# A change to a kernel

A Trainium2 kernel in raw Bass. Each change is traced through the code before it is run; then its result is given, and at the end why.

## The inputs

From the reference program:

~~~python
kernel_name = 'mk_lm_tower_d2_tok_ids256_r4_1a3ced'
~~~

The reference program's inputs, by name, type and shape:

~~~text
x: int32 [8, 512]
L0_tok_emb_byte: float32 [64, 64]
L0_tok_hash_tables: float32 [4, 1024, 64]
L0_tok_Wq: float32 [64, 64]
L0_tok_bq: float32 [64]
L0_tok_conv_w: float32 [64, 1, 4]
L0_tok_conv_b: float32 [64]
L0_tok_Win: float32 [132, 128]
L0_tok_b_in: float32 [128]
L0_tok_Wg: float32 [128, 32]
L0_tok_bg: float32 [32]
L0_tok_Wi: float32 [128, 32]
L0_tok_bi: float32 [32]
L0_tok_Wo: float32 [32, 128]
L0_tok_bo: float32 [128]
L0_tok_ln_g: float32 [128]
L0_tok_ln_b: float32 [128]
L0_tok_mlp_w: float32 [3, 128, 128]
L0_tok_mlp_b: float32 [3, 128]
L0_tok_Wout: float32 [128, 64]
L0_tok_bout: float32 [64]
L0_attn_Wq: float32 [64, 64]
L0_attn_bq: float32 [64]
L0_attn_Wk: float32 [64, 64]
L0_attn_bk: float32 [64]
L0_attn_Wv: float32 [64, 64]
L0_attn_bv: float32 [64]
L0_attn_Wo: float32 [64, 64]
L0_attn_bo: float32 [64]
L0_attn_shift_logits: float32 [4, 4]
L0_attn_alibi_slope: float32 [4]
L0_ffn_W1: float32 [64, 256]
L0_ffn_b1: float32 [256]
L0_ffn_Wg: float32 [256, 8]
L0_ffn_bg: float32 [8]
L0_ffn_Wd: float32 [8, 256, 64]
L0_ffn_bd: float32 [8, 64]
L1_attn_Wqkv: float32 [64, 1536]
L1_attn_bqkv: float32 [1536]
L1_attn_W0: float32 [512, 64]
L1_attn_b0: float32 [64]
L1_ffn_Wq_pk: float32 [64, 512]
L1_ffn_pk_keys: float32 [2, 64, 8, 32]
L1_ffn_Wq: float32 [64, 512]
L1_ffn_keys_table: float32 [32768, 64]
L1_ffn_values_table: float32 [32768, 64]
L1_ffn_Wo: float32 [512, 64]
~~~

## The kernel

This version passes the check below. Parts that the changes do not touch are left out, as marked.

~~~python
from contextlib import ExitStack
import concourse.bass as bass
from concourse import mybir
F32 = mybir.dt.float32
BF16 = mybir.dt.bfloat16
I32 = mybir.dt.int32
U32 = mybir.dt.uint32
ALU = mybir.AluOpType
ACT = mybir.ActivationFunctionType
AX = mybir.AxisListType
P = 128
D = 64
B, T = 8, 512
NTOK = B * T
TT = T // P
EPS = 1e-5
class Steps:
    def __init__(self, eng, sem):
        self.eng, self.sem, self.n = eng, sem, 0
    def did(self, ins):
        ins.then_inc(self.sem, 1)
        self.n += 1
        return self.n
    def wait(self, n=None):
        self.eng.wait_ge(self.sem, self.n if n is None else n)
    def restart(self):
        self.wait()
        self.eng.sem_clear(self.sem)
        self.n = 0
def held(eng, sem, value, passed):
    eng.wait_ge(sem, value)
    eng.sem_inc(passed, 1)
def bc(ap, axis, n):
    a = ap.unsqueeze(axis)
    shape = list(a.shape)
    shape[axis] = n
    return a.broadcast_to(shape)
# ... lines 38 to 44 left out
def ln_apply(dve, s, xn, x, moments, std):
    s.did(dve.reciprocal(std[:, :], std[:, :]))
    s.wait()
    for t in range(TT):
        ins = dve.tensor_scalar(xn[:, t, :], x[:, t, :], moments[:, t, 0:1], std[:, t:t + 1], ALU.subtract, ALU.mult)
# ... lines 50 to 58 left out
E_TOK, H_TOK, S_TOK, KC, NM, NR = 64, 128, 32, 4, 4, 3
VOCAB, BASE, HASH_MOD = 64, 257, 1024
WINDOWS, MATCH_OFFSETS = (2, 4, 8, 16), (1, 2, 4, 8)
NW, WMAX, CHUNK = len(WINDOWS), 16, 32
# ... lines 63 to 81 left out
def tower_tok(nc, w, x, xpad, h_out):
    with ExitStack() as ctx:
# ... lines 84 to 88 left out
        def sem(name):
            sems.append(ctx.enter_context(nc.semaphore("tok_" + name)))
            return sems[-1]
# ... lines 92 to 116 left out
        ident = sb("ident", [P, P])
# ... lines 118 to 131 left out
        loaded, gp_made, dve_made, pe_made = sem("loaded"), sem("gp_made"), sem("dve_made"), sem("pe_made")
        windows_loaded = sem("windows_loaded")
# ... lines 134 to 142 left out
        with nc.Block() as block:
# ... lines 144 to 152 left out
            def _(pool):
                pool.iota(vocab_id_i[:, :], [[0, 1]], base=0, channel_multiplier=1).then_inc(gp_made, 1)
                pool.iota(table_base[:, :], [[HASH_MOD, NW]], base=0, channel_multiplier=0).then_inc(gp_made, 1)
                pool.memset(ident[:, :], 0.0).then_inc(gp_made, 1)
# ... lines 157 to 212 left out
        rows = [sb(f"rows{b}", [P, TT, NW, E_TOK]) for b in R]
# ... lines 214 to 242 left out
        chars_in = [sem(f"chars_in{b}") for b in R]
        rows_in = [nc.alloc_semaphore(f"tok_rows_in{b}") for b in R]
        stored = [sem(f"stored{b}") for b in R]
# ... lines 246 to 248 left out
        S = {n: sem(n) for n in names.split()}
        dve_steps, pool_passed, pe_passed = sem("dve_steps"), sem("pool_passed"), sem("pe_passed")
        with nc.Block() as block:
# ... lines 252 to 278 left out
            def _(pool):
                pool.sem_inc(S["rows_used"], 2)
                with pool.Fori(0, B // 2) as i:
                    for b in R:
                        pool.wait_ge(S["rows_used"], 2 * i + b + 1)
# ... lines 284 to 291 left out
            def _(dve):
# ... lines 293 to 301 left out
                with dve.Fori(0, B // 2) as i:
# ... lines 303 to 311 left out
                    for b in R:
                        dve.wait_ge(S["q_ready"], n[b])
# ... lines 314 to 320 left out
                        dve.tensor_tensor(score[b][:, :, :], score[b][:, :, :], bc(smax[b][:, :], 2, NW), ALU.subtract).then_inc(S["scores_centred"], 1)
                    for b in R:
# ... lines 323 to 332 left out
                        dve.sem_inc(S["rows_used"], 1)
                        dve.tensor_reduce(feat[b][:, :, :], prod[b][:, :, :, :].rearrange("p t s e -> p t e s"), AX.X, ALU.add).then_inc(S["feat_ready"], 1)
                    for b in R:
# ... lines 336 to 339 left out
                        for k in range(1, KC):
                            s.wait()
                            ins = dve.scalar_tensor_tensor(conv[b][k % 2][:, :], featT[b][:, k:k + T], conv_w[:, k:k + 1], conv[b][(k + 1) % 2][:, :], ALU.mult, ALU.add)
                            if k < KC - 1:
                                s.did(ins)
                        ins.then_inc(S["conv_ready"], 1)
# ... lines 346 to 369 left out
                    for b in R:
# ... lines 371 to 375 left out
                        dve.tensor_scalar(hid[b][:, :], cen[b][:, :], ln_g[:, 0:1], ln_b[:, 0:1], ALU.mult, ALU.add).then_inc(S["hid_ready"], 1)
                    for l in range(NR):
                        for b in R:
                            dve.wait_ge(S["mlp_act"], 2 * NR * i + 2 * l + b + 1)
                            dve.tensor_tensor(hid[b][:, :], hid[b][:, :], hid_act[b][:, :], ALU.add).then_inc(S["mlp_ready"], 1)
# ... lines 381 to 388 left out
            def _(act):
                with act.Fori(0, B // 2) as i:
                    n = [2 * i + 1, 2 * i + 2]
                    for b in R:
                        act.wait_ge(S["scores_centred"], n[b])
                        act.activation(score_e[b][:, :, :], score[b][:, :, :], ACT.Exp, scale=float(E_TOK) ** -0.5).then_inc(S["exps_ready"], 1)
# ... lines 395 to 416 left out
            def _(pe):
                with pe.Fori(0, B // 2) as i:
                    n = [2 * i + 1, 2 * i + 2]
                    for b in R:
# ... lines 421 to 423 left out
                        mm.then_inc(S["q_ready"], 1)
# ... lines 425 to 468 left out
def shifted_attention(nc, w, h_in, h_out):
    with ExitStack() as ctx:
# ... lines 471 to 475 left out
        def sem(name):
            sems.append(ctx.enter_context(nc.semaphore("at0_" + name)))
            return sems[-1]
# ... lines 479 to 491 left out
        ident = sb("ident", [P, P])
# ... lines 493 to 497 left out
        loaded, gp_made, dve_made, act_made = sem("loaded"), sem("gp_made"), sem("dve_made"), sem("act_made")
# ... lines 499 to 527 left out
        ps_v = ps("ps_v", [P, T])
        x_in, x_used, stored = sem("x_in"), sem("x_used"), sem("stored")
# ... lines 530 to 532 left out
        S = {n: sem(n) for n in names.split()}
        dve_steps, gp_steps = sem("dve_steps"), sem("gp_steps")
        dve_passed, pe_passed, sp_passed = sem("dve_passed"), sem("pe_passed"), sem("sp_passed")
        LOADS = 16 * 10
        with nc.Block() as block:
# ... lines 538 to 546 left out
            def _(pool):
                pool.iota(dist_i[:, :], [[1, FB]], base=P - T, channel_multiplier=-1).then_inc(gp_made, 1)
                pool.memset(ident[:, :], 0.0).then_inc(gp_made, 1)
# ... lines 550 to 572 left out
            def _(dve):
# ... lines 574 to 599 left out
                dve.tensor_tensor(logits[:, :, :], logits[:, :, :], bc(lmax[:, :], 2, NSH), ALU.subtract).then_inc(dve_made, 1)
# ... lines 601 to 605 left out
                dve.tensor_tensor(logits[:, :, :], log_pi[:, :, :], bc(lmax[:, :], 2, NSH), ALU.mult).then_inc(dve_made, 1)
# ... lines 607 to 629 left out
        with nc.Block() as block:
# ... lines 631 to 637 left out
                def body(i, b, more):
                    if more:
                        load(i + 1, 1 - b)
                    held(sp, S["y_ready"], i + 1, sp_passed)
                    held(sp, stored, 16 * i + 32, sp_passed)
                    sp.dma_start(h_out[bass.ds(i * T, T), :].rearrange("(t p) d -> p t d", p=P), y[b][:, :, :]).then_inc(stored, 16)
# ... lines 644 to 646 left out
            def _(dve):
                dve.sem_clear(dve_steps)
# ... lines 649 to 662 left out
                def rests(k, m):
# ... lines 664 to 666 left out
                    dve.scalar_tensor_tensor(rest[m % 2][:, :], high[m % 2][:, :], less_high[m % 2][:, 0:1], ps_T[0:STACK, :],
                                             ALU.mult, ALU.add).then_inc(S["T_used"], 1)
                def stacks(k, b, m):
                    dst = kS[b][m // 2][:, PAD0:] if m % 2 else qS[b][m // 2][:, :]
                    dve.wait_ge(S["middle_ready"], 2 * HEADS0 * k + m + 1)
                    dve.scalar_tensor_tensor(dst, middle[m % 2][:, :], less_middle[m % 2][:, 0:1], rest[m % 2][:, :],
                                             ALU.mult, ALU.add).then_inc(S["parts_ready"], 1)
# ... lines 674 to 682 left out
                def body(i, b, more):
                    def maxima(u):
# ... lines 685 to 688 left out
                        for g in range(2):
                            held(dve, S["scores_ready"], 2 * UNITS * i + 2 * u + g + 1, dve_passed)
                            dve.tensor_tensor_reduce(att[k][:, 2 * g:2 * g + 2, :], ps_att[g][:, :, :], bias[:, h, 2 * g:2 * g + 2, off:off + T], 1.0, -3.0e38,
                                                     ALU.add, ALU.max, rowmax[k][:, g:g + 1]).then_inc(S["scores_used"], 1)
                        dve.wait_ge(S["scores_used"], 2 * UNITS * i + 2 * u + 2)
                        dve.tensor_reduce(negmax[k][:, :], rowmax[k][:, :], AX.X, ALU.max, negate=True).then_inc(S["max_ready"], 1)
# ... lines 695 to 726 left out
                    dve.sem_inc(S["y_ready"], 1)
# ... lines 728 to 730 left out
            def _(act):
# ... lines 732 to 734 left out
                def item(k, b, n):
                    act.wait_ge(S["T_ps"], use(k, n) + 1)
                    if n == TRANSPOSE:
                        act.activation(xnT[0:D, :], ps_T[0:D, :], ACT.Copy).then_inc(S["T_used"], 1)
                    elif n == VALUE:
                        act.activation(vT[:, PAD0:], ps_T[0:D, :], ACT.Copy).then_inc(S["T_used"], 1)
                    elif n < SUM:
                        act.activation(high[n % 2][:, :], ps_T[0:STACK, :], ACT.Copy).then_inc(S["high_ready"], 1)
                    else:
                        act.activation(vsum[b][:, :, :], ps_T[:, 0:TT * D].rearrange("p (t d) -> p t d", d=D), ACT.Copy).then_inc(S["T_used"], 1)
                def middles(k, m):
# ... lines 746 to 748 left out
                    act.activation(middle[m % 2][:, :], rest[m % 2][:, :], ACT.Copy).then_inc(S["middle_ready"], 1)
# ... lines 750 to 760 left out
                def body(i, b, more):
                    def exponentials(u):
                        act.wait_ge(S["max_ready"], UNITS * i + u + 1)
                        if u >= 2:
                            act.wait_ge(S["summed"], UNITS * i + u - 1)
                        act.activation(prob[u % 2][:, :, :], att[u % 2][:, :, :], ACT.Exp, bias=negmax[u % 2][:, 0:1],
                                       accum_out=total[u % 6][:, 0:1]).then_inc(S["probs_ready"], 1)
                    def transposed(u):
                        act.wait_ge(S["pT_ps"], UNITS * i + u + 1)
                        if u >= 2:
                            act.wait_ge(S["ctx_ps"], UNITS * i + u - 1)
                        act.activation(probT[u % 2][:, :, :], ps_pT[:, :].rearrange("p (t q) -> p t q", t=TT), ACT.Copy).then_inc(S["pT_ready"], 1)
                    for step in range(UNITS + 3):
                        if more and step == FIRST - 1:
                            root(i + 1)
                        if more and 0 <= step - FIRST < ITEMS:
                            step_of(i + 1, 1 - b, step - FIRST)
                        if step >= 3:
                            transposed(step - 3)
                        if step < UNITS:
                            exponentials(step)
                sequences(act, prepare, body)
            @block.gpsimd
            def _(pool):
                pool.sem_clear(gp_steps)
                s = Steps(pool, gp_steps)
                def summed_values(k, part):
# ... lines 788 to 792 left out
                    else:
                        s.wait()
                        pool.tensor_tensor(vsumT[0][:, :], vsumT[0][:, :], vsumT[1][:, :], ALU.add).then_inc(S["vsum_made"], 1)
# ... lines 796 to 799 left out
                def body(i, b, more):
                    for u in range(UNITS):
                        pool.wait_ge(S["probs_ready"], UNITS * i + u + 1)
                        if u >= 3:
                            pool.wait_ge(S["pT_ps"], UNITS * i + u - 2)
                        pool.tensor_tensor(psum_p[u % 3][:, :, :], prob[u % 2][:, 0:2, :], prob[u % 2][:, 2:4, :], ALU.add).then_inc(S["summed"], 1)
                        if more and 0 <= u - FIRST - 2 < 3:
                            summed_values(i + 1, u - FIRST - 2)
# ... lines 808 to 886 left out
PAIRS = HEADS1 // 2
ROWS3 = 3 * NTOK
BD_PARTS = 3
def experts_and_projection(nc, w, w1_, h_in, h_out, qkvT):
    with ExitStack() as ctx:
# ... lines 892 to 896 left out
        def sem(name):
            sems.append(ctx.enter_context(nc.semaphore("exp_" + name)))
            return sems[-1]
# ... lines 900 to 912 left out
        ident = sb("ident", [P, P])
# ... lines 914 to 930 left out
        rows = [sb(f"rows{f}", [P, T, 3]) for f in range(PAIRS)]
# ... lines 932 to 935 left out
        loaded, gp_made = sem("loaded"), sem("gp_made")
        stored = [sem(f"stored{f}") for f in range(PAIRS)]
        names = ("x_in x_used moments_ready std_ready xn_ready y_moments_ready y_std_ready yn_ready T_ps T_used hid_ps hid_ready "
                 "gates_exp y_ps y_used y_ready y_stored rows_ps rows_dve rows_act")
        S = {n: sem(n) for n in names.split()}
        dve_steps, dve_passed, pe_passed, sp_passed = sem("dve_steps"), sem("dve_passed"), sem("pe_passed"), sem("sp_passed")
        with nc.Block() as block:
# ... lines 943 to 955 left out
            def _(pool):
                pool.iota(expert_id_i[:, :], [[1, EXPERTS]], base=0, channel_multiplier=0).then_inc(gp_made, 1)
                pool.memset(ident[:, :], 0.0).then_inc(gp_made, 1)
# ... lines 959 to 1000 left out
        with nc.Block() as block:
            @block.sync
            def _(sp):
                for f in range(PAIRS):
                    sp.sem_inc(stored[f], 16)
                sp.sem_inc(S["y_stored"], 32)
                def load(k, b):
                    sp.dma_start(x[b][:, :, :], h_in[bass.ds(k * T, T), :].rearrange("(t p) d -> p t d", p=P)).then_inc(S["x_in"], 16)
                def store_rows(k, f):
                    held(sp, S["rows_act"], 8 * k + 2 * f + 4, sp_passed)
                    held(sp, S["rows_dve"], 4 * k + f + 2, sp_passed)
                    sp.dma_start(qkvT[f, :, bass.ds(k * 3 * T, 3 * T)], rows[f][:, :, :].rearrange("p t c -> p (t c)")).then_inc(stored[f], 16)
                def body(k, b, experts, more, project):
                    if more:
                        if project:
                            held(sp, S["x_used"], k, sp_passed)
                        held(sp, S["x_in"], 16 * k + 16, sp_passed)
                        load(k + 1, 1 - b)
                    if project:
                        store_rows(k - 1, 0)
                        store_rows(k - 1, 1)
                    if experts:
                        held(sp, S["y_ready"], k + 1, sp_passed)
                        held(sp, S["y_stored"], 16 * k + 32, sp_passed)
                        sp.dma_start(h_out[bass.ds(k * T, T), :].rearrange("(t p) d -> p t d", p=P), y[b][:, :, :]).then_inc(S["y_stored"], 16)
                    if project:
                        store_rows(k - 1, 2)
                        store_rows(k - 1, 3)
# ... lines 1029 to 1031 left out
                sp.wait_ge(S["y_stored"], 16 * (B + 2))
            @block.vector
            def _(dve):
# ... lines 1035 to 1045 left out
                def first():
                    dve.sem_clear(dve_steps)
# ... lines 1048 to 1051 left out
                def copy_rows(k, f):
                    dve.wait_ge(stored[f], 16 * k + 16)
                    dve.wait_ge(S["rows_ps"], 12 * k + 3 * f + 1)
                    dve.tensor_copy(rows[f][:, :, 0], ps_r[0][:, :]).then_inc(S["rows_dve"], 1)
                def route(k):
# ... lines 1057 to 1060 left out
                    dve.tensor_tensor(prob[:, :, :], g, bc(pmax[:, :], 2, EXPERTS), ALU.subtract).then_inc(S["T_used"], 1)
# ... lines 1062 to 1080 left out
                def weigh(k, b, t):
                    if t == 0:
                        dve.wait_ge(S["y_stored"], 16 * k + 16)
# ... lines 1084 to 1089 left out
                def body(k, b, experts, more, project):
                    if project:
                        transposed(use_projected(k), ynT)
                        copy_rows(k - 1, 0)
                        copy_rows(k - 1, 1)
                    if more:
                        moment(k + 1, 1 - b)
                        normalised(k + 1, 1 - b)
                    if experts:
                        route(k)
                        for t in range(TT):
                            weigh(k, b, t)
                    if more:
                        transposed(use_next(k), xnT[1 - b])
                    if experts:
                        s.wait()
                        s.did(dve.tensor_tensor(y[b][:, :, :], y[b][:, :, :], x[b][:, :, :], ALU.add))
                        s.wait()
                        dve.sem_inc(S["x_used"], 1)
                        dve.sem_inc(S["y_ready"], 1)
                        ln_moments(dve, s, y[b], stats[1], moments[1])
                        dve.sem_inc(S["y_moments_ready"], 1)
                    if project:
                        copy_rows(k - 1, 2)
                    if experts:
                        dve.wait_ge(S["y_std_ready"], k + 1)
                        ln_apply(dve, s, xn[1], y[b], moments[1], std[1]).then_inc(S["yn_ready"], 1)
                    if project:
                        copy_rows(k - 1, 3)
                    if experts:
                        s.restart()
                pipeline(dve, first, body)
            @block.scalar
            def _(act):
# ... lines 1124 to 1126 left out
                def copy_rows(k, f):
                    act.wait_ge(stored[f], 16 * k + 16)
                    for c in range(1, 3):
                        act.wait_ge(S["rows_ps"], 12 * k + 3 * f + c + 1)
                        act.activation(rows[f][:, :, c], ps_r[c][:, :], ACT.Copy).then_inc(S["rows_act"], 1)
                def body(k, b, experts, more, project):
                    if experts:
                        for c in range(HC0):
                            act.wait_ge(S["hid_ps"], HC0 * k + c + 1)
                            act.activation(hidT[b][:, c, :], ps_hid[c][:, :], ACT.Gelu).then_inc(S["hid_ready"], 1)
                    if project:
                        copy_rows(k - 1, 0)
                        copy_rows(k - 1, 1)
                    if more:
                        root(0, k + 1, S["moments_ready"], S["std_ready"])
                    if experts:
                        act.wait_ge(S["T_used"], use_gates(k) + 2)
                        act.activation(prob[:, :, :], prob[:, :, :], ACT.Exp).then_inc(S["gates_exp"], 1)
                    if project:
                        copy_rows(k - 1, 2)
                    if experts:
                        root(1, k, S["y_moments_ready"], S["y_std_ready"])
                    if project:
                        copy_rows(k - 1, 3)
# ... lines 1151 to 1168 left out
                def body(k, b, experts, more, project):
                    if experts:
                        pe.wait_ge(S["T_used"], 3 * k + 1 if project else 2)
                        for c in range(HC0):
                            pe.wait_ge(S["hid_ready"], HC0 * k + c + 1)
                            pe.matmul(ps_hid[c][:, :], w1[:, c * P:(c + 1) * P], xnT[b][:, :], start=True, stop=True).then_inc(S["hid_ps"], 1)
                    if project:
                        transposes(use_projected(k), S["yn_ready"], k, xn[1])
                        pe.wait_ge(S["T_used"], use_projected(k) + 2)
                        rows_of(k - 1, 0)
                        rows_of(k - 1, 1)
                    if experts:
                        pe.wait_ge(S["hid_ready"], HC0 * k + 2 * HC0)
                        pe.wait_ge(S["T_used"], use_gates(k) + 1)
                        for t in range(TT):
                            gates = ps_T[:, t * EXPERTS:(t + 1) * EXPERTS]
                            for c in range(HC0):
                                pe.matmul(gates, hidT[b][:, c, t * P:(t + 1) * P], wg[:, c, :], start=(c == 0), stop=False)
                            mm = pe.matmul(gates, ones_row[:, :], bg[:, :], start=False, stop=True)
                        mm.then_inc(S["T_ps"], 1)
                        for t in range(TT):
                            pe.wait_ge(S["y_used"], TT * k + t + 1)
                            for c in range(HC0):
                                pe.matmul(ps_y[t % 2][:, :], hidT[b][:, c, t * P:(t + 1) * P], wd[:, c, :], start=(c == 0), stop=False)
                            pe.matmul(ps_y[t % 2][:, :], ones_parts[:, :], bd_part[:, :], start=False, stop=True).then_inc(S["y_ps"], 1)
                    if more:
                        transposes(use_next(k), S["xn_ready"], k + 2, xn[0])
                    if project:
                        rows_of(k - 1, 2)
                        rows_of(k - 1, 3)
                pipeline(pe, lambda: transposes(0, S["xn_ready"], 1, xn[0]), body)
        clear_semaphores(nc, sems)
HEADS2, NKEYS, DKEY, TOPK = 8, 64, 32, 16
NKV = NKEYS * NKEYS
GROUPS = 2 * HEADS2
# ... lines 1204 to 1206 left out
while _a < TOPK:
    _n = TOPK // (_a + 1)
    _e = _a
    while _e < TOPK and TOPK // (_e + 1) == _n:
        _e += 1
    RUNS.append((_a, _e, _n))
    _a = _e
CANDS = sum((e - a) * n for a, e, n in RUNS)
KV = 2 * D
# ... lines 1216 to 1254 stand in the diff
def idx_probs(u):
    return PAIRS + u + max(0, (u - 1) // HEADS2)
def idx_outs(t):
    return PAIRS + min(8 * t + 9, UN) + t
TUSES = PAIRS + UN + TT
OUSES = UN + TT
def idx_values(u):
    return u + u // HEADS2
def sequence_pipeline(nc, w1, w2, qkvT, h_in, h_mid, h_out):
    with ExitStack() as ctx:
# ... lines 1265 to 1269 left out
        def sem(name):
            sems.append(ctx.enter_context(nc.semaphore("sq_" + name)))
            return sems[-1]
        R = range(2)
        SCALE = float(D) ** -0.5
        ident = sb("ident", [P, P])
# ... lines 1276 to 1280 left out
        d_negmax, d_bias, d_diag, d_sums, d_attn = (sb("d_" + n, [P, UN]) for n in ("negmax", "bias", "diag", "sums", "attn"))
# ... lines 1282 to 1304 left out
        cand_rest = sb("cand_rest", [P, HEADS2, CANDS])
        cand_row = sb("cand_row", [P, HEADS2, CANDS])
        best = sb("best", [P, HEADS2, TOPK])
        best_at = sb("best_at", [P, HEADS2, TOPK], U32)
        best_at_f = sb("best_at_f", [P, HEADS2, TOPK])
        is_cand = [sb(f"is_cand{k}", [P, TOPK, CANDS]) for k in R]
        row_f = sb("row_f", [P, HEADS2, TOPK])
        row = [sb(f"row{b}", [P, HEADS2, TOPK], I32) for b in R]
        weight = [sb(f"weight{b}", [P, HEADS2, TOPK]) for b in R]
        wsum = sb("wsum", [P, HEADS2])
        rows = [sb(f"rows{k}", [P, TOPK, KV]) for k in range(GSLOTS)]
        qT = [sb(f"qT{b}", [P, PAIRS, T]) for b in R]
        kv = [sb(f"kv{b}", [P, TT, 2, HEADS2, D]) for b in R]
# ... lines 1318 to 1321 left out
        c_negmax, c_sums, c_inv = (sb("c_" + n, [P, UN]) for n in ("negmax", "sums", "inv"))
        prob = [sb(f"prob{k}", [P, T]) for k in R]
        probT = [sb(f"probT{k}", [P, T]) for k in R]
        out = [sb(f"out{k}", [P, HEADS2, D]) for k in R]
        outT = sb("outT", [P, PAIRS, P])
        y = sb("y", [P, TT, D])
        ps_d = [ps(f"ps_d{k}") for k in R]
        ps_v = ps("ps_v")
        ps_f = ps("ps_f")
        ps_c = [ps(f"ps_c{k}") for k in R]
        ps_t = ps("ps_t")
        ps_o = ps("ps_o")
# ... lines 1334 to 1343 stand in the diff
            def _(sp):
                for dst, src in ((wpkT, "Wq_pkT"), (keysT, "keysT")):
                    sp.dma_start(dst[:, :, :], w2[src]).then_inc(loaded, 16)
                sp.wait_ge(loaded, 32)
                sp.dma_start(wq[:, :], w2["Wq"]).then_inc(loaded, 16)
                sp.dma_start(wo[:, :, :], w2["Wo"].rearrange("(f p) o -> p f o", p=P)).then_inc(loaded, 16)
# ... lines 1350 to 1356 left out
            def _(pool):
                pool.iota(head_base_i[:, :], [[NKV, HEADS2]], base=0, channel_multiplier=0).then_inc(gp_made, 1)
                pool.iota(cand_id_i[:, :], [[1, CANDS]], base=0, channel_multiplier=0).then_inc(gp_made, 1)
                pool.memset(ident[:, :], 0.0).then_inc(gp_made, 1)
                pool.memset(future[:, :], 0.0).then_inc(gp_made, 1)
                pool.wait_ge(gp_made, 4)
                pool.affine_select(out=ident[:, :], in_=ident[:, :], compare_op=ALU.not_equal, fill=1.0, base=0,
# ... lines 1364 to 1385 left out
        with nc.Block() as block:
            @block.sync
            def _(sp):
                for name in ("d_used", "c_used"):
# ... lines 1390 to 1392 left out
                sp.sem_inc(S["y_stored"], 16)
                def body(r):
                    if r.dia:
                        sp.wait_ge(S["d_used"], r.at(1, 2))
                        for m, dst in enumerate((d_q, d_k, d_v)):
                            src = qkvT[:, :, bass.ds(r.at(T, T + m * NTOK), T)].rearrange("f p t -> p f t")
                            sp.dma_start(dst[:, :, :], src).then_inc(S["d_in"], 16)
                        sp.dma_start(d_x[:, :, :], h_in[bass.ds(r.at(T, T), T), :].rearrange("(t p) d -> p t d", p=P)).then_inc(S["d_in"], 16)
                    if r.cau:
                        held(sp, S["c_used"], r.at(1, 0), sp_passed)
                        for t in range(TT):
                            sp.wait_ge(mid_stored[t], r.at(16, 16))
                        sp.dma_start(c_x[:, :, :], h_mid[bass.ds(r.at(T, -T), T), :].rearrange("(t p) d -> p t d", p=P)).then_inc(S["c_in"], 16)
                    if r.dia:
                        for t in range(TT):
                            sp.wait_ge(S["mid_ready"], r.at(TT, TT + t + 1))
                            sp.dma_start(h_mid[bass.ds(r.at(T, T + t * P), P), :], mid[:, t, :]).then_inc(mid_stored[t], 16)
                    if r.cau:
                        sp.wait_ge(S["y_ready"], r.at(1, 0))
                        sp.dma_start(h_out[bass.ds(r.at(T, -T), T), :].rearrange("(t p) d -> p t d", p=P), y[:, :, :]).then_inc(S["y_stored"], 16)
                rounds(sp, body)
                for t in range(TT):
                    sp.wait_ge(mid_stored[t], 16 * (B + 1))
# ... lines 1416 to 1428 stand in the diff
                rounds(pool, body)
            @block.tensor
            def _(pe):
                pe.sem_inc(S["d_exp"], 2)
                pe.sem_inc(S["d_vals_used"], 1)
                pe.sem_inc(S["f_used"], 1)
                pe.sem_inc(S["c_scores"], 1)
# ... lines 1436 to 1441 stand in the diff
                    def o_at(n):
                        return r.at(OUSES, n - OUSES)
                    def diagonal_scores(u):
                        t, h = divmod(u, HEADS1)
                        f = slice((h % 2) * D, (h % 2 + 1) * D)
                        pe.wait_ge(S["d_exp"], r.at(UN, UN + u + 1))
                        pe.matmul(ps_d[u % 2][:, :], d_k[f, h // 2, t * P:(t + 1) * P], d_q[f, h // 2, :],
                                  start=True, stop=True).then_inc(S["d_scores"], 1)
                    def causal_scores(u):
                        t, h = divmod(u, HEADS2)
                        f = slice((h % 2) * D, (h % 2 + 1) * D)
                        pe.wait_ge(S["c_probs"], r.at(UN, u + 1 - UN))
                        q = qT[1 - r.par][f, h // 2, t * P:(t + 1) * P]
# ... lines 1455 to 1458 left out
                        pe.matmul(ps_c[u % 2][:, own], ident[:, :], future[:, :], start=False, stop=True).then_inc(S["c_scores"], 1)
                    def causal_transposes(u):
                        pe.wait_ge(S["c_probs"], r.at(UN, u + 3 - UN))
                        pe.wait_ge(S["t_used"], t_at(idx_probs(u) + 1))
                        for k in range(u // HEADS2 + 1):
                            mm = pe.transpose(ps_t[:, k * P:(k + 1) * P], prob[u % 2][:, k * P:(k + 1) * P], ident[:, :])
                        mm.then_inc(S["t_ps"], 1)
                    def causal_values(u):
                        t, h = divmod(u, HEADS2)
                        pe.wait_ge(S["t_used"], t_at(idx_probs(u) + 2))
                        pe.wait_ge(S["o_used"], o_at(idx_values(u) + 1))
                        for k in range(t + 1):
                            mm = pe.matmul(ps_o[:, 0:D], probT[u % 2][:, k * P:(k + 1) * P], kv[1 - r.par][:, k, 1, h, :],
                                           start=(k == 0), stop=(k == t))
                        mm.then_inc(S["o_ps"], 1)
                    def causal_projection(t):
                        pe.wait_ge(S["t_used"], t_at(idx_outs(t) + 1))
                        pe.wait_ge(S["o_used"], o_at(idx_values(8 * t + 7) + 2))
                        for f in range(PAIRS):
                            mm = pe.transpose(ps_t[:, f * P:(f + 1) * P], out[t % 2][:, 2 * f:2 * f + 2, :].rearrange("p h c -> p (h c)"), ident[:, :])
                        mm.then_inc(S["t_ps"], 1)
                        pe.wait_ge(S["t_used"], t_at(idx_outs(t) + 2))
# ... lines 1481 to 1486 stand in the diff
                        for f in range(PAIRS):
                            pe.wait_ge(S["t_used"], t_at(f + 1))
                            for t in range(TT):
                                mm = pe.transpose(ps_t[:, t * P:(t + 1) * P], kv[1 - r.par][:, t, 0, 2 * f:2 * f + 2, :].rearrange("p h c -> p (h c)"), ident[:, :])
                            mm.then_inc(S["t_ps"], 1)
                        pe.wait_ge(S["t_used"], t_at(PAIRS + 1))
                        causal_scores(0)
                    if r.dia:
                        pe.wait_ge(S["d_in"], r.at(64, 128))
                        diagonal_scores(0)
                    for j in range(UN + 2):
                        t, h = divmod(j, 8)
                        if r.dia and j + 1 < UN:
                            diagonal_scores(j + 1)
                        if r.cau:
                            if j + 1 < UN:
                                causal_scores(j + 1)
                            if 1 <= j <= UN:
# ... lines 1505 to 1507 left out
                        if j < UN and 2 <= h <= 4 and r.compared(t):
                            x = xnT[:, (t + 2 + r.early) % TT, :]
                            pe.wait_ge(S["f_used"], r.front_uses(t) + h - 1)
                            if h < 4:
                                mm = pe.matmul(ps_f[:, :], x, wsim[:, (h - 2) * 512:(h - 1) * 512], start=True, stop=True)
                            else:
                                for f in range(PAIRS):
                                    mm = pe.matmul(ps_f[:, f * P:(f + 1) * P], wq[:, f * P:(f + 1) * P], x, start=True, stop=True)
# ... lines 1516 to 1524 stand in the diff
                        if r.cau and j >= 9 and h == 1:
                            causal_projection(t - 1)
                rounds(pe, body)
            @block.scalar
            def _(act):
                def body(r):
                    def t_at(n):
                        return r.at(TUSES, n - TUSES)
                    if r.cau:
                        for f in range(PAIRS):
                            act.wait_ge(S["t_ps"], t_at(f + 1))
                            act.activation(kT[:, f, :], ps_t[:, :], ACT.Copy).then_inc(S["t_used"], 1)
                    for j in range(UN + 2):
                        t, h = divmod(j, 8)
                        if r.dia and j < UN:
                            act.wait_ge(S["d_bias"], r.at(UN, UN + j + 1))
                            act.wait_ge(S["d_exp"], r.at(UN, UN + j + 1))
                            act.activation(exp_out[j % 2][:, :], ps_d[j % 2][:, :], ACT.Exp, bias=d_bias[:, j:j + 1], scale=SCALE,
                                           accum_out=d_sums[:, j:j + 1]).then_inc(S["d_exp"], 1)
                        if r.cau:
                            if j < UN:
                                w_ = (t + 1) * P
                                act.wait_ge(S["c_max"], r.at(UN, j + 1 - UN))
                                act.activation(prob[j % 2][:, 0:w_], ps_c[j % 2][:, 0:w_], ACT.Exp, bias=c_negmax[:, j:j + 1],
                                               accum_out=c_sums[:, j:j + 1]).then_inc(S["c_probs"], 1)
                            if 1 <= j <= UN:
                                u = j - 1
                                w_ = (u // HEADS2 + 1) * P
                                if u >= 2:
                                    act.wait_ge(S["o_ps"], r.at(OUSES, idx_values(u - 2) + 1 - OUSES))
                                act.wait_ge(S["t_ps"], t_at(idx_probs(u) + 1))
                                act.activation(probT[u % 2][:, 0:w_], ps_t[:, 0:w_], ACT.Copy).then_inc(S["t_used"], 1)
                        if j < UN and 2 <= h <= 4 and r.compared(t):
                            n = (t + 2 + r.early) % TT
                            act.wait_ge(S["f_ps"], r.front_uses(t) + h - 1)
                            if h < 4:
                                if h == 2:
                                    act.wait_ge(S["sim_used"], r.at(TT, t + 3 + r.early))
                                ins = act.activation(sim[n % 2][:, (h - 2) * HEADS2:(h - 1) * HEADS2, :], ps_f[:, :].rearrange("p (g k) -> p g k", k=NKEYS), ACT.Copy)
                                ins.then_inc(S["f_used"], 1)
# ... lines 1565 to 1567 left out
                            else:
                                past(act, S["c_scores"], r.at(UN, (1 - UN) if t < 2 else (8 * (t - 1) + 1 - UN)))
                                half = r.par if t < 2 and not r.early else 1 - r.par
                                act.activation(qT[half][:, :, n * P:(n + 1) * P], ps_f[:, :].rearrange("p (f t) -> p f t", t=P), ACT.Copy,
                                               scale=float(D) ** -0.5).then_inc(S["f_used"], 1)
                                act.wait_ge(S["f_used"], r.front_uses(t) + 4)
                                act.sem_inc(S["q_ready"], 1)
                        if j < UN and h == 5 and r.chosen(t):
                            act.wait_ge(S["best_centred"], r.at(TT, t + 2 + r.early))
                            wt = weight[(t + 1 + r.early) % 2]
                            act.activation(wt[:, :, :], wt[:, :, :], ACT.Exp).then_inc(S["weight_exp"], 1)
                        if j < UN and h == 7 and r.dia:
                            a = d_attn[:, t * HEADS1:(t + 1) * HEADS1]
                            act.wait_ge(S["d_pre"], r.at(TT, TT + t + 1))
                            act.activation(a, a, ACT.Exp).then_inc(S["d_attn"], 1)
                            act.wait_ge(S["moments_ready"], r.at(TT, TT + t + 1))
                            act.activation(std[:, :], moments[:, 1:2], ACT.Sqrt, bias=eps[:, 0:1]).then_inc(S["std_ready"], 1)
                            act.wait_ge(S["f_ps"], r.front_uses(t) + (3 if r.compared(t) else 0) + 1)
                            act.activation(xnT[:, t, :], ps_f[0:D, 0:P], ACT.Copy).then_inc(S["f_used"], 1)
# ... lines 1587 to 1592 stand in the diff
                s = Steps(dve, dve_steps)
                dve.sem_inc(S["sim_used"], 2)
                def diagonal_unit(r, u):
                    t = u // HEADS1
                    dve.wait_ge(S["d_scores"], r.at(UN, UN + u + 1))
                    s.did(dve.tensor_tensor(diag_out[u % 2][:, :], ps_d[u % 2][:, t * P:(t + 1) * P], ident[:, :], ALU.mult))
                    s.did(dve.tensor_reduce(d_negmax[:, u:u + 1], ps_d[u % 2][:, :], AX.X, ALU.max, negate=True))
                    s.wait()
                    s.did(dve.tensor_reduce(d_diag[:, u:u + 1], diag_out[u % 2][:, :], AX.X, ALU.add))
                    dve.tensor_scalar(d_bias[:, u:u + 1], d_negmax[:, u:u + 1], SCALE, None, ALU.mult).then_inc(S["d_bias"], 1)
                    if u % HEADS1 == HEADS1 - 1:
                        units = slice(u + 1 - HEADS1, u + 1)
                        s.wait()
                        dve.wait_ge(S["d_bias"], r.at(UN, UN + u + 1))
                        dve.scalar_tensor_tensor(d_attn[:, units], d_diag[:, units], SCALE, d_bias[:, units], ALU.mult, ALU.add).then_inc(S["d_pre"], 1)
                def diagonal_tile(r, t):
# ... lines 1609 to 1611 left out
                    s.did(dve.tensor_tensor(d_x[:, t, :], d_x[:, t, :], b0[:, :], ALU.add))
# ... lines 1613 to 1616 left out
                    s.did(dve.tensor_tensor(weighted[:, :, :], ps_v[:, :].rearrange("p (h o) -> p h o", o=D), bc(d_attn[:, units], 2, D), ALU.mult))
                    s.wait()
                    dve.sem_inc(S["d_vals_used"], 1)
# ... lines 1620 to 1671 left out
                def table_rows(heads):
                    for h in heads:
# ... lines 1674 to 1678 left out
                        s.did(dve.tensor_reduce(row_f[:, h, :], eq, AX.X, ALU.add))
                    s.wait()
                def choose(r, t, piece):
                    b = (t + 1 + r.early) % 2
                    if piece == 0:
                        held(dve, S["sim_ready"], r.at(TT, t + 2 + r.early), dve_passed)
# ... lines 1685 to 1690 left out
                    elif piece == 3:
                        best8(HEADS2, best, best_at, cand, cand_rest)
                    elif piece == 4:
                        next8(HEADS2, best, best_at, cand_rest)
                        dve.tensor_tensor(weight[b][:, :, :], best[:, :, :], best[:, :, 0:1].broadcast_to([P, HEADS2, TOPK]), ALU.subtract).then_inc(S["best_centred"], 1)
                        s.did(dve.tensor_copy(best_at_f[:, :, :], best_at[:, :, :]))
                        s.wait()
                    elif piece == 5:
                        table_rows(range(HEADS2 // 2))
                    elif piece == 6:
                        table_rows(range(HEADS2 // 2, HEADS2))
                        s.did(dve.tensor_copy(row[b][:, :, :], row_f[:, :, :]))
                        s.wait()
                        dve.sem_inc(S["row_ready"], 1)
                        dve.wait_ge(S["weight_exp"], r.at(TT, t + 2 + r.early))
                        s.did(dve.tensor_reduce(wsum[:, :], weight[b][:, :, :], AX.X, ALU.add))
# ... lines 1707 to 1724 stand in the diff
                    dve.wait_ge(S["c_scores"], r.at(UN, u + 2 - UN))
                    dve.tensor_reduce(c_negmax[:, u:u + 1], ps_c[u % 2][:, 0:w_], AX.X, ALU.max, negate=True).then_inc(S["c_max"], 1)
                def causal_normalise(r, u):
                    t, h = divmod(u, HEADS2)
                    dve.wait_ge(S["o_ps"], r.at(OUSES, idx_values(u) + 1 - OUSES))
                    s.did(dve.reciprocal(c_inv[:, u:u + 1], c_sums[:, u:u + 1]))
                    s.wait()
                    dve.tensor_scalar(out[t % 2][:, h, :], ps_o[:, 0:D], c_inv[:, u:u + 1], None, ALU.mult).then_inc(S["o_used"], 1)
                def causal_tile(r, t):
                    if t == 0:
                        dve.wait_ge(S["c_in"], r.at(16, 0))
                        dve.wait_ge(S["y_stored"], r.at(16, 0))
                    dve.wait_ge(S["o_ps"], r.at(OUSES, idx_values(8 * t + 7) + 2 - OUSES))
                    dve.tensor_tensor(y[:, t, :], ps_o[:, 0:D], c_x[:, t, :], ALU.add).then_inc(S["o_used"], 1)
                    if t == TT - 1:
                        dve.wait_ge(S["o_used"], r.at(OUSES, 1))
                        dve.sem_inc(S["y_ready"], 1)
                        dve.sem_inc(S["c_used"], 1)
                def body(r):
                    if r.dia:
# ... lines 1745 to 1750 stand in the diff
                            choose(r, t, h)
                        if r.cau and j < UN:
# ... lines 1753 to 1760 stand in the diff
                            diagonal_tile(r, t)
                    s.restart()
                rounds(dve, body)
        clear_semaphores(nc, sems)
LAID = (["x"] + ["L0_tok_" + n for n in (
    "emb_byteT hash_rows Wq bq conv_w conv_b Win b_in Wg bg Wi bi WoT bo ln_g ln_b mlp_w mlp_bT Wout bout").split()]
# ... lines 1767 to 1811 left out
~~~

## The check

Each version is built for the chip and then run in the instruction-level simulator with its race detector on. The run must end, and the outputs must be finite and agree with the reference within bounds. A version can fail by a data race, a semaphore race, a deadlock, NaN or inf, wrong values, a read of memory that it has not written, or a refusal by the build. The simulator fills memory that was never written with NaN and refuses most reads of bytes that still belong to an earlier tile.

## Change 1, to the kernel above

~~~diff
--- before.py
+++ after.py
@@ -1216,39 +1216,31 @@
 GSLOTS = 4
 UN = TT * HEADS2
 class Round:
-    def __init__(self, q, c):
-        self.q, self.c = q, c
+    def __init__(self, c):
+        self.c = c
         self.par = c % 2
-        loop = q is not None
-        self.dia = loop or c < B - 1
-        self.mix = loop or 0 <= c < B
-        self.cau = loop or c >= 1
-        self.early = int(not loop and c < 0)
+        self.dia = c < B - 1
+        self.mix = 0 <= c < B
+        self.cau = c >= 1
+        self.early = int(c < 0)
     def at(self, each, offset):
-        if self.q is None:
-            return each * self.c + offset
-        return 2 * each * self.q + (each * self.c + offset)
+        return each * self.c + offset
     def chosen(self, t):
         if self.early:
             return t == 2
-        return self.q is not None or 4 * self.c + t + 1 < B * TT
+        return 4 * self.c + t + 1 < B * TT
     def compared(self, t):
         if self.early:
             return t in (1, 2)
-        return self.q is not None or 4 * self.c + t + 2 < B * TT
+        return 4 * self.c + t + 2 < B * TT
     def front_uses(self, t):
         if self.early:
             return t + 3 * max(0, t - 1)
         each = 3 if not self.dia else 4
         return self.at(16, 10 + each * t)
 def rounds(eng, body):
-    body(Round(None, -1))
-    body(Round(None, 0))
-    with eng.Fori(0, B // 2 - 1) as q:
-        body(Round(q, 1))
-        body(Round(q, 2))
-    body(Round(None, B - 1))
-    body(Round(None, B))
+    for c in range(-1, B + 1):
+        body(Round(c))
 def past(eng, sem, value):
     if not isinstance(value, int) or value > 0:
         eng.wait_ge(sem, value)
@@ -1334,10 +1326,10 @@
         loaded, gp_made, dve_made, pe_made, zeroed = sem("loaded"), sem("gp_made"), sem("dve_made"), sem("pe_made"), sem("zeroed")
         names = ("d_in d_used d_scores d_bias d_exp d_pre d_attn d_vals d_vals_used mid_ready "
                  "moments_ready std_ready xn_ready f_ps f_used sim_ready sim_used best_centred weight_exp row_ready "
-                 "rows_used q_ready kv_ready c_in c_used c_scores c_max c_probs t_ps t_used o_ps o_used y_ready y_stored")
+                 "weight_ready rows_weighted mix_ps mix_used q_ready kv_ready c_in c_used c_scores c_max c_probs t_ps t_used o_ps o_used y_ready y_stored")
         S = {n: sem(n) for n in names.split()}
         mid_stored = [sem(f"mid_stored{t}") for t in range(TT)]
-        dve_steps, sp_passed, dve_passed, pe_passed, pool_passed = (sem(n) for n in ("dve_steps", "sp_passed", "dve_passed", "pe_passed", "pool_passed"))
+        dve_steps, sp_passed, dve_passed, pe_passed, pool_passed, act_passed = (sem(n) for n in ("dve_steps", "sp_passed", "dve_passed", "pe_passed", "pool_passed", "act_passed"))
         gathered = [nc.alloc_semaphore(f"sq_gathered{k}") for k in range(GSLOTS)]
         with nc.Block() as block:
             @block.sync
@@ -1416,13 +1408,12 @@
                 sp.wait_ge(S["y_stored"], 16 * (B + 1))
             @block.gpsimd
             def _(pool):
-                pool.sem_inc(S["rows_used"], GSLOTS)
                 def body(r):
                     for j in range(UN if r.mix else 0):
                         t, h = divmod(j, HEADS2)
                         if h == 0:
                             held(pool, S["row_ready"], r.at(TT, t + 1), pool_passed)
-                        held(pool, S["rows_used"], r.at(UN, j + 1), pool_passed)
+                        held(pool, S["mix_ps"], r.at(UN, j + 1), pool_passed)
                         for k in range(TOPK):
                             pool.indirect_dma_start(rows[j % GSLOTS][:, k, :], None, w2["table"],
                                                     bass.IndirectOffsetOnAxis(row[t % 2][:, h, k:k + 1], 0)).then_inc(gathered[j % GSLOTS], 16)
@@ -1436,6 +1427,8 @@
                 pe.sem_inc(S["c_probs"], 2)
                 pe.sem_inc(S["t_used"], 1)
                 pe.sem_inc(S["o_used"], 1)
+                pe.sem_inc(S["mix_used"], 1)
+                pe.sem_inc(S["mix_ps"], GSLOTS)
                 def body(r):
                     def t_at(n):
                         return r.at(TUSES, n - TUSES)
@@ -1481,6 +1474,15 @@
                         for f in range(PAIRS):
                             mm = pe.matmul(ps_o[:, 0:D], outT[:, f, :], wo[:, f, :], start=(f == 0), stop=(f == PAIRS - 1))
                         mm.then_inc(S["o_ps"], 1)
+                    def mix(u):
+                        held(pe, S["mix_used"], r.at(UN, u + 1), pe_passed)
+                        if r.dia and u % HEADS2 == HEADS2 - 1:
+                            pe.wait_ge(S["d_vals_used"], r.at(TT, TT + u // HEADS2 + 2))
+                        held(pe, S["rows_weighted"], r.at(UN, u + 1), pe_passed)
+                        slot = rows[u % GSLOTS]
+                        for g in range(TOPK // 4):
+                            mm = pe.matmul(ps_v[:, :], ident[:, :], slot[:, 4 * g:4 * g + 4, :].rearrange("p k c -> p (k c)"), start=(g == 0), stop=(g == TOPK // 4 - 1))
+                        mm.then_inc(S["mix_ps"], 1)
                     if r.cau:
                         pe.wait_ge(S["q_ready"], r.at(TT, 0))
                         held(pe, S["kv_ready"], r.at(1, 0), pe_passed)
@@ -1516,9 +1518,14 @@
                             mm.then_inc(S["f_ps"], 1)
                         if j < UN and h == 7 and r.dia:
                             pe.wait_ge(S["d_vals_used"], r.at(TT, TT + t + 1))
+                            if r.mix:
+                                pe.wait_ge(S["mix_used"], r.at(UN, j + 1))
                             for f in range(PAIRS):
                                 mm = pe.matmul(ps_v[:, f * P:(f + 1) * P], d_v[:, f, t * P:(t + 1) * P], w0[:, f, :], start=True, stop=True)
                             mm.then_inc(S["d_vals"], 1)
+                        if r.mix and j < UN:
+                            mix(j)
+                        if j < UN and h == 7 and r.dia:
                             pe.wait_ge(S["f_used"], r.front_uses(t) + (3 if r.compared(t) else 0) + 1)
                             held(pe, S["xn_ready"], r.at(TT, TT + t + 1), pe_passed)
                             pe.transpose(ps_f[0:D, 0:P], xn[:, :], ident[:, :]).then_inc(S["f_ps"], 1)
@@ -1587,6 +1594,14 @@
                         if r.cau and j >= 9 and h == 1:
                             act.wait_ge(S["t_ps"], t_at(idx_outs(t - 1) + 1))
                             act.activation(outT[:, :, :], ps_t[:, :].rearrange("p (f t) -> p f t", t=P), ACT.Copy).then_inc(S["t_used"], 1)
+                        if r.mix and j < UN:
+                            if h == 0:
+                                held(act, S["weight_ready"], r.at(TT, t + 1), act_passed)
+                            act.wait_ge(gathered[j % GSLOTS], r.at(16 * TOPK * UN // GSLOTS, 16 * TOPK * (j // GSLOTS + 1)))
+                            slot = rows[j % GSLOTS]
+                            for k in range(TOPK):
+                                ins = act.activation(slot[:, k, :], slot[:, k, :], ACT.Copy, scale=weight[t % 2][:, h, k:k + 1])
+                            ins.then_inc(S["rows_weighted"], 1)
                 rounds(act, body)
             @block.vector
             def _(dve):
@@ -1707,18 +1722,13 @@
                         s.wait()
                         s.did(dve.reciprocal(wsum[:, :], wsum[:, :]))
                         s.wait()
-                        s.did(dve.tensor_tensor(weight[b][:, :, :], weight[b][:, :, :], bc(wsum[:, :], 2, TOPK), ALU.mult))
-                        s.wait()
+                        dve.tensor_tensor(weight[b][:, :, :], weight[b][:, :, :], bc(wsum[:, :], 2, TOPK), ALU.mult).then_inc(S["weight_ready"], 1)
                 def mix(r, u):
                     t, h = divmod(u, HEADS2)
-                    slot = rows[u % GSLOTS]
-                    dve.wait_ge(gathered[u % GSLOTS], r.at(16 * TOPK * UN // GSLOTS, 16 * TOPK * (u // GSLOTS + 1)))
-                    s.did(dve.tensor_tensor(slot[:, :, :], slot[:, :, :], bc(weight[t % 2][:, h, :], 2, KV), ALU.mult))
-                    s.wait()
-                    s.did(dve.tensor_reduce(kv[r.par][:, t, :, h, :], slot[:, :, :].rearrange("p j (m c) -> p m c j", m=2), AX.X, ALU.add))
-                    s.wait()
-                    dve.sem_inc(S["rows_used"], 1)
+                    dve.wait_ge(S["mix_ps"], r.at(UN, u + 1 + GSLOTS))
+                    dve.tensor_reduce(kv[r.par][:, t, :, h, :], ps_v[:, :].rearrange("p (k m c) -> p m c k", k=4, m=2), AX.X, ALU.add).then_inc(S["mix_used"], 1)
                     if u == UN - 1:
+                        dve.wait_ge(S["mix_used"], r.at(UN, UN + 1))
                         dve.sem_inc(S["kv_ready"], 1)
                 def causal_max(r, u):
                     w_ = (u // HEADS2 + 1) * P
@@ -1745,6 +1755,8 @@
                         held(dve, S["d_in"], r.at(64, 128), dve_passed)
                     for j in range(UN + 2):
                         t, h = divmod(j, 8)
+                        if r.mix and 1 <= j <= UN:
+                            mix(r, j - 1)
                         if r.dia and j < UN:
                             diagonal_unit(r, j)
                         if j < UN and r.chosen(t):
@@ -1753,8 +1765,6 @@
                             causal_max(r, j)
                         if r.cau and j >= 2:
                             causal_normalise(r, j - 2)
-                        if r.mix and j < UN:
-                            mix(r, j)
                         if r.cau and j >= 9 and h == 1:
                             causal_tile(r, t - 1)
                         if r.dia and j < UN and h == 7:
~~~

### Trace

1. The diff, hunk by hunk.
 a. `Round` and `rounds`: the `Fori` over q is gone and ten rounds c = -1..8 are unrolled; `at` becomes `each * c + offset`.
 b. Names: `rows_used` goes; `weight_ready`, `rows_weighted`, `mix_ps`, `mix_used` and `act_passed` come.
 c. Pool: the `rows_used` credit and wait become a wait on `mix_ps`.
 d. PE start: credits `mix_used` 1 and `mix_ps` GSLOTS = 4.
 e. PE `mix(u)`: four accumulating identity matmuls of `rows[u % 4]` into `ps_v`.
 f. PE at h == 7: an added `mix_used` wait before the `d_v` matmuls, and `mix(j)` placed between those and the `xn` transpose.
 g. ACT, end of each j: waits `weight_ready` and `gathered`, scales 16 row slices in place, increments `rows_weighted`.
 h. DVE `choose` piece 6: the weight product now increments `weight_ready`.
 i. DVE `mix`: reduces `ps_v` into `kv[r.par]`, increments `mix_used`.
 j. DVE body: `mix(r, j - 1)` at the head of step j instead of `mix(r, j)` later.

2. Hunk a. The old loop ran q = 0..2 with c = 1 and 2, so rounds 1..6, between rounds -1, 0 and 7, 8. The new range gives the same ten rounds. For q = 1, c = 1 the old `at` gave `2 * each + each + offset`, which is round 3's value. Parity also agrees. In the loop the flags were all true, and they are true for c = 1..6: `c < 7`, `0 <= c < 8`, `c >= 1`. `chosen(3)` at c = 6 asks 28 < 32, and `compared(3)` asks 29 < 32, both true as before.

3. Hunks c to e, slot counts. `mix_ps` starts at 4 and rises by one per unit, so after unit u of round c it is 32c + u + 5. Pool at c = 0, j = 4 waits for 5, which is unit 0 complete and slot 0 read. At j = 31 it waits for 32, which is unit 27, the last user of slot 3. DVE `mix(u)` waits for 32c + u + 5, which is exactly unit u. These agree.

4. Bank `ps_v`: can two uses overlap? `mix_used` starts at 1 and is 32c + u + 2 after DVE reads unit u. PE `mix(u)` waits for 32c + u + 1, so unit u - 1 has been read. At h == 7 the `d_v` matmuls wait for `r.at(UN, j + 1)`, again unit j - 1. `mix(j)` then waits for `d_vals_used` at 4c + 4 + t + 2. With credit 1 and four tiles per round from c = -1, that value is reached when tile t of this round has been read. Shape: 4 rows of KV = 128 make 512 fp32, one bank. Accumulation uses `start` on g = 0 only. The sharing is ordered.

5. Is `weight[t % 2]` overwritten while ACT still reads it? DVE piece 4 at j = 8t + 4 writes the half used by tile t - 1. At the head of that step DVE has waited for `mix_ps` of unit 8t + 3, which PE issues after `rows_weighted` of that unit, which ACT issues after all of tile t - 1. The chain closes it. `weight_ready` is 1 after round -1 (t = 2 only), and ACT at c = 0, j = 0 waits for 1. At j = 8 it waits for 2, given by piece 6 at j = 6.

6. ACT operands: `slot[:, k, :]` is SBUF in and out, with a per-partition scale. The Trainium skill's ScalarE page allows a `[128,1]` pointer scale. `gathered` at j = 0 waits for 256 = 16 DMAs of 16, and the last trip of round 0 waits for 2048. Both match the Pool loop.

7. Where does the moved PE order meet ACT's order at h == 7? PE at step j with `r.dia` and `r.mix` now issues the `d_v` matmuls, then `mix(j)`, then `pe.transpose(ps_f[0:D, 0:P], xn[:, :], ident[:, :]).then_inc(S["f_ps"], 1)`. Before its matmuls `mix(j)` does `held(pe, S["rows_weighted"], r.at(UN, u + 1), pe_passed)`. In ACT's body the h == 7 block ends with `act.wait_ge(S["f_ps"], r.front_uses(t) + (3 if r.compared(t) else 0) + 1)` and the `xnT` copy. The new scaling that increments `rows_weighted` stands after that block. Does ACT need the transpose that PE has placed behind `mix(j)`?

8. Numbers for c = 0, t = 0, j = 7. `front_uses(0)` is 16*0 + 10 = 10; `compared(0)` holds (2 < 32), so ACT waits for `f_ps` >= 14. Increments so far: round -1 gives 3 each for t = 1 and t = 2, plus four `xn` transposes, 10 in all. Steps j = 2, 3, 4 of round 0 give three more, 13. This agrees with ACT's own waits for 11, 12 and 13 at h = 2, 3, 4, so no hidden credit exists. The fourteenth increment is the `xn` transpose of j = 7.

9. PE at the same step: `mix(7)` needs `rows_weighted` >= 8. The only increment is ACT's, one per unit, and no credit for it appears among PE's added lines or elsewhere in the diff. After ACT's steps 0..6 the value is 7. The eighth comes after ACT passes its `f_ps` wait. So ACT waits for 14 on `f_ps` with 13 given, and PE waits for 8 on `rows_weighted` with 7 given.

10. Could queue behaviour let either overtake? The skill's TensorE page says MATMULs start and complete in program order, and only LDWEIGHTS is pulled ahead; here PE's stream itself is held at the wait. ACT's queue is strict FIFO by the same page. DVE cannot help: its increments feed `mix_used`, `d_vals_used`, `xn_ready` and `moments_ready`, none of which is either missing count. Round -1 escapes because `r.mix` is false there, so its four transposes go through.

11. The remaining place, DVE's end of round: `mix(31)` at j = 32 waits for `mix_used` 32c + 33, its own increment, before `kv_ready`. That agrees with the credit of 1.

12. Weighing: the slot, bank and weight hand-overs all count out, and no unordered access was found on the way to the first h == 7 of a mixing round. At c = 0, j = 7 the two engines hold each other on every schedule: PE's transpose stands behind `mix(7)`, which needs ACT's scaling, and ACT's scaling stands behind a wait for that transpose. The forecast is a hang in the first round that mixes.

Verdict before the run: it deadlocks (chance of passing: 3 in 100).

### Result

The version deadlocked.

~~~text
DeadlockException: Deadlock detected!
simulate(): machine quiescent with 22 timeline(s) still parked — deadlock:
  core 0 I-20574: parked on SemWait { wait: SyncWait { sync_type: semaphore, id: 232, ant_name: Some("sq_rows_weighted"), wait_mode: sem_ge_imm, wait_value: Some(8), wait_reg: None }, receive_overhead_ns: 12 }
  core 0 I-27678: parked on SemWait { wait: SyncWait { sync_type: semaphore, id: 224, ant_name: Some("sq_f_ps"), wait_mode: sem_ge_imm, wait_value: Some(14), wait_reg: None }, receive_overhead_ns: 8 }
  core 0 I-35412: parked on SemWait { wait: SyncWait { sync_type: semaphore, id: 233, ant_name: Some("sq_mix_ps"), wait_mode: sem_ge_imm, wait_value: Some(12), wait_reg: None }, receive_overhead_ns: 7 }
[cut]
~~~

## Trying a fix

Steps 7 to 9 found it: PE waits for `sq_rows_weighted` 8, ACT for `sq_f_ps` 14. In causal rounds `mix(9)` likewise precedes `causal_projection(0)`, whose `t_ps` ACT awaits before scaling. `mix(j)` must follow everything that ACT's step awaits, so PE's step must end with it.

~~~diff
--- before.py
+++ after.py
@@ -1524,7 +1524,4 @@
                                 mm = pe.matmul(ps_v[:, f * P:(f + 1) * P], d_v[:, f, t * P:(t + 1) * P], w0[:, f, :], start=True, stop=True)
                             mm.then_inc(S["d_vals"], 1)
-                        if r.mix and j < UN:
-                            mix(j)
-                        if j < UN and h == 7 and r.dia:
                             pe.wait_ge(S["f_used"], r.front_uses(t) + (3 if r.compared(t) else 0) + 1)
                             held(pe, S["xn_ready"], r.at(TT, TT + t + 1), pe_passed)
@@ -1532,4 +1529,6 @@
                         if r.cau and j >= 9 and h == 1:
                             causal_projection(t - 1)
+                        if r.mix and j < UN:
+                            mix(j)
                 rounds(pe, body)
             @block.scalar
~~~

PE now gives the `xn` transpose and the projection before it waits for ACT's scaling. DVE reads unit j only at the head of step j + 1, after `diagonal_tile` and `causal_tile` of step j, so no new circle shows. The counts on `ps_v` stay as they were. The risk is a race in later rounds, which the early hang hid, or a wait in the left-out lines of PE or `diagonal_tile`. Chance of passing: 84 in 100.

The patched version passed the check.

The pass confirms that `mix(j)` at the end of PE's step breaks the wait cycle, and the race detector found no race in the later rounds of that version; the patched version was not run on a chip. The placement behind `causal_projection(t - 1)` was not tested alone. It cures the fault, giving up `mix(j)` ahead of those transposes. "PE's step must end with it" is too strong: by the printed lines, ACT's scaling could instead move ahead of its `f_ps` and `t_ps` waits, which was not run.

## Why change 1 failed

The code gives the rule: each engine's waits stand in program order, so a wait must not precede work that its producer needs first. Before the change DVE did both the weighing and the reduction, so PE and ACT exchanged nothing over `rows`. A chip would hang too, since the waits cannot be met; the Trainium skill's page on debugging hangs lists unsatisfiable waits as a cause.

The trace in hindsight. Steps 7 to 9 decided it, and the counts match the printed waits. The result settles that no unseen credit rescued either semaphore. For step 4, the read of `ps_v` in `diagonal_tile` and the `d_vals_used` increment behind it are printed; that the left-out lines hold no later read of the bank was assumed, and the pass of the patched version agrees with it. The trace did not test the order of `mix(j)` against `causal_projection`, which would meet ACT's `outT` copy at j = 9 of round 1; no run showed that second cycle by itself.

To carry over. When a change makes one engine wait for another, put the two streams side by side and check that the new wait stands after everything the other engine needs from the waiting one, directly or through a third engine, before it makes the increment. One new wait can close a cycle with a wait that was there before.
